# First version of a fused two-layer graph network kernel in direct Bass: on-chip row pointers, degree sorting, three GCN layers, edge-softmax layer, two layer norms

A Trainium2 kernel in raw Bass, reviewed for correctness before it was run.

## The reference

~~~python
import numpy as np
import jax
import jax.numpy as jnp
def _softmax(x, axis=-1):
    return jax.nn.softmax(x, axis=axis)
def _gelu(x):
    return jax.nn.gelu(x, approximate=True)
def _silu(x):
    return jax.nn.silu(x)
def _sigmoid(x):
    return jax.nn.sigmoid(x)
def _layernorm(x, axis=-1, eps=1e-05):
    m = jnp.mean(x, axis=axis, keepdims=True)
    v = jnp.var(x, axis=axis, keepdims=True)
    return (x - m) / jnp.sqrt(v + eps)
def _scatter_add(tgt, idx, src, axis=0):
    return tgt.at[idx].add(src)
def _segment_sum(src, seg, n):
    return jax.ops.segment_sum(src, seg, n)
kernel_name = 'mk_gnn_resnorm_d2_gnn_r32_90d917'
def setup_inputs(seed: int=0):
    np.random.seed(seed)
    _w = jnp.asarray
    def _rec_inputs():
        import jax
        import jax.numpy as jnp
        _gk = jax.random.key(seed)
        x = -0.0009044 + 1 * jax.random.normal(jax.random.fold_in(_gk, 1), (3125, 16), jnp.float32)
        _s = jax.random.randint(jax.random.fold_in(_gk, 2), (50000,), 0, 3125, jnp.int32)
        _d = jax.random.randint(jax.random.fold_in(_gk, 3), (50000,), 0, 3125, jnp.int32)
        _loop = jnp.arange(3125, dtype=jnp.int32)
        src = jnp.concatenate([_s, _d, _loop])
        dst = jnp.concatenate([_d, _s, _loop])
        _o = jnp.argsort(dst, stable=True)
        src = src[_o]
        dst = dst[_o]
        edge_attr_16 = -3.57403e-05 + 0.999761 * jax.random.normal(jax.random.fold_in(_gk, 12), (103125, 16), jnp.float32)
        return (x, src, dst, edge_attr_16)
    x, src, dst, edge_attr_16 = _rec_inputs()
    def _L0_gnn_setup():
        import jax, jax.numpy as jnp
        import numpy as np
        N_NODES = 3125
        N_EDGES = 100000
        FEAT = 16
        HID = 64
        key = jax.random.key(seed)
        ks = jax.random.split(key, 8)
        x = jax.random.normal(ks[0], (N_NODES, FEAT), dtype=jnp.float32)
        edge_index = jax.random.randint(ks[1], (2, N_EDGES), 0, N_NODES, dtype=jnp.int64)
        W1 = jax.random.normal(ks[2], (FEAT, HID), dtype=jnp.float32) * (1.0 / np.sqrt(FEAT))
        b1 = jax.random.normal(ks[3], (HID,), dtype=jnp.float32) * 0.01
        W2 = jax.random.normal(ks[4], (HID, HID), dtype=jnp.float32) * (1.0 / np.sqrt(HID))
        b2 = jax.random.normal(ks[5], (HID,), dtype=jnp.float32) * 0.01
        W3 = jax.random.normal(ks[6], (HID, FEAT), dtype=jnp.float32) * (1.0 / np.sqrt(HID))
        b3 = jax.random.normal(ks[7], (FEAT,), dtype=jnp.float32) * 0.01
        return {'x': x, 'edge_index': edge_index, 'W1': W1, 'b1': b1, 'W2': W2, 'b2': b2, 'W3': W3, 'b3': b3}
    _L0_gnn_all = _L0_gnn_setup()
    _L0_gnn_in = {k: v for k, v in _L0_gnn_all.items() if k in ('W1', 'b1', 'W2', 'b2', 'W3', 'b3')}
    del _L0_gnn_all
    def _L1_gnn_setup():
        import jax, jax.numpy as jnp
        import numpy as np
        N_NODES = 30000
        N_EDGES = 9375
        IN_FEATS = 16
        OUT_FEATS = 16
        EDGE_DIM = 16
        key = jax.random.key(seed)
        ks = jax.random.split(key, 8)
        feat = jax.random.normal(ks[0], (N_NODES, IN_FEATS), dtype=jnp.float32)
        efeat = jax.random.normal(ks[1], (N_EDGES, EDGE_DIM), dtype=jnp.float32)
        W_msg = jax.random.normal(ks[2], (EDGE_DIM, IN_FEATS * OUT_FEATS), dtype=jnp.float32) * 0.1
        b_msg = jnp.zeros((IN_FEATS * OUT_FEATS,), dtype=jnp.float32)
        W_attn = jax.random.normal(ks[3], (EDGE_DIM, IN_FEATS * OUT_FEATS), dtype=jnp.float32) * 0.1
        b_attn = jnp.zeros((IN_FEATS * OUT_FEATS,), dtype=jnp.float32)
        src = jax.random.randint(ks[4], (N_EDGES,), 0, N_NODES, dtype=jnp.int32)
        dst = jax.random.randint(ks[5], (N_EDGES,), 0, N_NODES, dtype=jnp.int32)
        return {'feat': feat, 'efeat': efeat, 'W_msg': W_msg, 'b_msg': b_msg, 'W_attn': W_attn, 'b_attn': b_attn, 'src': src, 'dst': dst}
    _L1_gnn_all = _L1_gnn_setup()
    _L1_gnn_in = {k: v for k, v in _L1_gnn_all.items() if k in ('W_msg', 'b_msg', 'W_attn', 'b_attn')}
    del _L1_gnn_all
    return {'x': x, 'src': src, 'dst': dst, 'edge_attr_16': edge_attr_16, 'L0_gnn_W1': _L0_gnn_in['W1'], 'L0_gnn_b1': _L0_gnn_in['b1'], 'L0_gnn_W2': _L0_gnn_in['W2'], 'L0_gnn_b2': _L0_gnn_in['b2'], 'L0_gnn_W3': _L0_gnn_in['W3'], 'L0_gnn_b3': _L0_gnn_in['b3'], 'L1_gnn_W_msg': _L1_gnn_in['W_msg'], 'L1_gnn_b_msg': _L1_gnn_in['b_msg'], 'L1_gnn_W_attn': _L1_gnn_in['W_attn'], 'L1_gnn_b_attn': _L1_gnn_in['b_attn']}
def reference(x, src, dst, edge_attr_16, L0_gnn_W1, L0_gnn_b1, L0_gnn_W2, L0_gnn_b2, L0_gnn_W3, L0_gnn_b3, L1_gnn_W_msg, L1_gnn_b_msg, L1_gnn_W_attn, L1_gnn_b_attn):
    import jax
    import jax.numpy as jnp
    def _L0_gnn_ref(x, edge_index, W1, b1, W2, b2, W3, b3):
        import jax, jax.numpy as jnp
        import numpy as np
        N_NODES = 3125
        N_EDGES = 100000
        FEAT = 16
        HID = 64
        N = x.shape[0]
        loops = jnp.arange(N, dtype=edge_index.dtype)
        row = jnp.concatenate([edge_index[0], loops])
        col = jnp.concatenate([edge_index[1], loops])
        deg = jax.ops.segment_sum(jnp.ones_like(col, dtype=x.dtype), col, num_segments=N)
        deg_inv_sqrt = jnp.where(deg > 0, jax.lax.rsqrt(jnp.maximum(deg, 1e-12)), 0.0)
        norm = deg_inv_sqrt[row] * deg_inv_sqrt[col]
        def gcn_layer(h, W, b):
            h = h @ W
            msg = norm[:, None] * h[row]
            agg = jax.ops.segment_sum(msg, col, num_segments=N)
            return agg + b
        h = jax.nn.relu(gcn_layer(x, W1, b1))
        h = jax.nn.relu(gcn_layer(h, W2, b2))
        return gcn_layer(h, W3, b3)
    def _L1_gnn_ref(feat, efeat, W_msg, b_msg, W_attn, b_attn, src, dst):
        import jax, jax.numpy as jnp
        import numpy as np
        N_NODES = 30000
        N_EDGES = 9375
        IN_FEATS = 16
        OUT_FEATS = 16
        EDGE_DIM = 16
        N, in_f = feat.shape
        E = efeat.shape[0]
        w_m = (efeat @ W_msg + b_msg).reshape(E, in_f, -1)
        w_a = (efeat @ W_attn + b_attn).reshape(E, in_f, -1)
        h_src = feat[src][:, :, None]
        e1 = w_m * h_src
        e2 = w_a * h_src
        seg_max = jax.ops.segment_max(e2, dst, num_segments=N)
        ex = jnp.exp(e2 - seg_max[dst])
        denom = jax.ops.segment_sum(ex, dst, num_segments=N)
        attn = ex / denom[dst]
        ft = jax.ops.segment_sum(e1 * attn, dst, num_segments=N)
        return ft.sum(axis=1)
    edge_index = jnp.stack([src, dst])
    x = _layernorm(x + _L0_gnn_ref(x, edge_index, L0_gnn_W1, L0_gnn_b1, L0_gnn_W2, L0_gnn_b2, L0_gnn_W3, L0_gnn_b3), axis=-1)
    x = _layernorm(x + _L1_gnn_ref(x, edge_attr_16, L1_gnn_W_msg, L1_gnn_b_msg, L1_gnn_W_attn, L1_gnn_b_attn, src, dst), axis=-1)
    return x
_drawn_inputs = setup_inputs
def setup_inputs(seed=0):
    import zlib
    import numpy as np
    out = dict(_drawn_inputs(seed))
    spreads = {'L1_gnn_b_msg': (0.0, 0.1), 'L1_gnn_b_attn': (0.0, 0.1)}
    factors = {'L0_gnn_W1': 6.361, 'L0_gnn_b1': 8.0, 'L0_gnn_b2': 8.0, 'L0_gnn_b3': 5.51}
    for name, (base, spread) in spreads.items():
        noise = np.random.default_rng([zlib.crc32(name.encode()), seed]).standard_normal(out[name].shape)
        drawn = base * np.exp(spread * noise) if base else spread * noise
        out[name] = jnp.asarray(drawn.astype(out[name].dtype))
    for name, factor in factors.items():
        out[name] = (out[name] * factor).astype(out[name].dtype)
    return out
~~~

## The kernel

A first version; none has passed the check yet.

The kernel turns the sorted `dst` list into row pointers on chip, sorts nodes by degree and walks pairs of 128-node tiles in levels of eight edge slots, so that each pair runs only as many levels as its largest degree needs. GCN layers gather neighbour rows, sum them per tile and then multiply by the weights, with a ones row carrying the bias. The edge-softmax layer rebuilds fp32-accurate edge weights from three-way bf16 splits. It runs an online softmax with a running peak and fade factor, overlapping Pool gathers, PE, ACT and DVE through counting semaphores.

~~~python
from contextlib import ExitStack
import concourse.bass as bass
from concourse import mybir
P = 128
F32 = mybir.dt.float32
BF16 = mybir.dt.bfloat16
I32 = mybir.dt.int32
ALU = mybir.AluOpType
ACT = mybir.ActivationFunctionType
AX_X = mybir.AxisListType.X
RMAX = bass.bass_isa.ReduceOp.max
N = 3125
E = 103125
FEAT = 16
HID = 64
CH = FEAT * FEAT
NT = -(-(N + 1) // P)
NT += NT % 2
NP = NT * P
NPAIR = NT // 2
PAD = NP
NB = -(-E // P)
SLOT = 8
EP = E + SLOT
FAR = 4096
CAP = 4000
TERMS = 6
KROWS = TERMS * FEAT + 4
MASKED = -1e30
EPS = 1e-5
def gnn_kernel(nc, x, src, dst, edge_attr, W1, b1, W2, b2, W3, b3, W_msg, b_msg, W_attn, b_attn, out):
    rec = nc.dram_tensor("node_records", [NP, 4], I32, kind="Internal").ap()
    key_row = nc.dram_tensor("key_row", [NP], F32, kind="Internal").ap()
    table = [nc.dram_tensor(f"table{i}", [PAD + 1, f], F32, kind="Internal").ap()
             for i, f in enumerate((FEAT, HID, HID, FEAT))]
    out_pad = nc.dram_tensor("out_pad", [NP, FEAT], F32, kind="Internal").ap()
    with ExitStack() as ctx:
        def sb(name, shape, dt=F32):
            return ctx.enter_context(nc.sbuf_tensor(name, shape, dt))
        def sem(name):
            return ctx.enter_context(nc.semaphore(name))
        ident = sb("ident", [P, P])
        identb = sb("identb", [P, P], BF16)
        ones_row = sb("ones_row", [1, P])
        slot_no = sb("slot_no", [P, 2, SLOT])
        node_i = sb("node_i", [P, NT + 1], I32)
        node_f = sb("node_f", [P, NT + 1])
        firsts_i = sb("firsts_i", [1, NB], I32)
        firsts_r = sb("firsts_r", [1, NB])
        firsts = sb("firsts", [P, NB])
        junk = sb("junk", [P, NP])
        key_all = sb("key_all", [P, NP])
        blk_f = sb("blk_f", [P, NT + 1])
        blk_i = sb("blk_i", [P, NT + 1], I32)
        dst_blk = sb("dst_blk", [P, NT + 1, P], I32)
        below = sb("below", [P, NT + 1])
        rowptr = sb("rowptr", [P, NT + 1])
        deg_n = sb("deg_n", [P, NT])
        key = sb("key", [P, NT])
        rank_f = sb("rank_f", [P, NT])
        rank_i = sb("rank_i", [P, NT], I32)
        rec_n = sb("rec_n", [P, NT, 4], I32)
        rec_p = sb("rec_p", [P, NT, 4], I32)
        ids = sb("ids", [P, NT], I32)
        start_p = sb("start_p", [P, NT], I32)
        deg_p = sb("deg_p", [P, NT])
        has_edge = sb("has_edge", [P, NT])
        dinv = sb("dinv", [P, NT])
        deg_max = sb("deg_max", [P, NT])
        lev_f = sb("lev_f", [1, NPAIR])
        lev_i = sb("lev_i", [1, NPAIR], I32)
        levels = sb("levels", [1, NPAIR + 1], I32)
        lev_sum = sb("lev_sum", [1, 1])
        one_col = sb("one_col", [P, 1])
        eps_col = sb("eps_col", [P, 1])
        xp = sb("xp", [P, NT, FEAT])
        gfeat = sb("gfeat", [P, NT, HID])
        agg = sb("agg", [P, NT, HID])
        part = [sb(f"part{h}", [P, HID]) for h in range(2)]
        z = sb("z", [P, 2, HID])
        zT = sb("zT", [HID + 1, 2 * P])
        wb = [sb("w1b", [FEAT + 1, HID]), sb("w2b", [HID + 1, HID]), sb("w3b", [HID + 1, FEAT])]
        x1 = sb("x1", [P, NT, FEAT])
        cen = sb("cen", [P, NT, FEAT])
        sq = sb("sq", [P, NT, FEAT])
        stat = sb("stat", [P, NT])
        pad_row = sb("pad_row", [1, 2 * HID])
        cursor = sb("cursor", [P, 2], I32)
        remain = sb("remain", [P, 2])
        src_run = [sb(f"src_run{h}", [P, SLOT], I32) for h in range(2)]
        src_rel = sb("src_rel", [P, 2, SLOT])
        used_slot = sb("used_slot", [P, 2, SLOT])
        slot_idx = sb("slot_idx", [P, 2 * SLOT], I32)
        nbr = [sb(f"nbr{h}", [P, SLOT * HID]) for h in range(2)]
        attr = [sb(f"attr{h}", [P, SLOT * FEAT]) for h in range(2)]
        hole = [sb(f"hole{h}", [P, SLOT]) for h in range(2)]
        wf = sb("wf", [P, 2 * CH])
        wres = sb("wres", [P, 2 * CH])
        wsplit = sb("wsplit", [FEAT, 3, 2 * CH], BF16)
        bsplit = sb("bsplit", [1, 3, 2 * CH], BF16)
        bf = sb("bf", [1, 2 * CH])
        bres = sb("bres", [1, 2 * CH])
        mask_w = sb("mask_w", [1, 2 * CH], BF16)
        wk = sb("wk", [KROWS, 2 * CH], BF16)
        terms = [sb(f"terms{h}", [P, SLOT, KROWS], BF16) for h in range(2)]
        res1 = sb("res1", [P, SLOT, FEAT])
        termsT = [sb(f"termsT{h}", [KROWS, SLOT * P], BF16) for h in range(2)]
        e2 = [sb(f"e2{h}", [P, SLOT, CH]) for h in range(2)]
        exm = [sb(f"exm{h}", [P, SLOT, 2 * CH]) for h in range(2)]
        e1 = sb("e1", [P, SLOT, CH])
        cmax = sb("cmax", [P, CH])
        peak = [sb(f"peak{h}", [P, CH]) for h in range(2)]
        mdiff = sb("mdiff", [P, CH])
        fade = [sb(f"fade{h}", [P, CH]) for h in range(2)]
        acc = [sb(f"acc{h}", [P, 2, CH]) for h in range(2)]
        rden = sb("rden", [P, CH])
        ratio = sb("ratio", [P, CH])
        ft = sb("ft", [P, FEAT])
        x2 = sb("x2", [P, NT, FEAT])
        bank = [ctx.enter_context(nc.psum_tensor(f"bank{i}", [P, 512], F32)) for i in range(2)]
        pw = ctx.enter_context(nc.psum_tensor("pw", [P, 4, 512], F32))
        pt = ctx.enter_context(nc.psum_tensor("pt", [P, SLOT * P], BF16))
        psum_acc = ctx.enter_context(nc.psum_tensor("psum_acc", [P, 2 * CH], F32))
        s_in = sem("s_in")
        s_wk = sem("s_wk")
        s_const = sem("s_const")
        s_frow = sem("s_frow")
        s_fbc = sem("s_fbc")
        s_blk = sem("s_blk")
        s_dblk = sem("s_dblk")
        s_key = sem("s_key")
        s_keyd = sem("s_keyd")
        s_keyb = sem("s_keyb")
        s_rank = sem("s_rank")
        s_recd = sem("s_recd")
        s_recp = sem("s_recp")
        s_place = sem("s_place")
        s_dmax = sem("s_dmax")
        s_lev = sem("s_lev")
        s_sqrt_in = sem("s_sqrt_in")
        s_sqrt = sem("s_sqrt")
        s_xp = sem("s_xp")
        s_wsp = sem("s_wsp")
        s_pads = sem("s_pads")
        s_padz = sem("s_padz")
        s_g = sem("s_g")
        s_tab = sem("s_tab")
        s_z = sem("s_z")
        s_zt = sem("s_zt")
        s_ztc = sem("s_ztc")
        s_mm = sem("s_mm")
        s_h = sem("s_h")
        s_pool = sem("s_pool")
        s_srun = sem("s_srun")
        c_srun = sem("c_srun")
        c_nbr = [sem(f"c_nbr{h}") for h in range(2)]
        c_nbr_free = [sem(f"c_nbr_free{h}") for h in range(2)]
        s_nbr = [sem(f"s_nbr{h}") for h in range(2)]
        s_nbr_free = [sem(f"s_nbr_free{h}") for h in range(2)]
        s_attr = [sem(f"s_attr{h}") for h in range(2)]
        s_attr_free = [sem(f"s_attr_free{h}") for h in range(2)]
        s_hole = sem("s_hole")
        s_hi = sem("s_hi")
        s_mid = sem("s_mid")
        s_r1 = sem("s_r1")
        s_lo = sem("s_lo")
        s_tT = sem("s_tT")
        s_tTc = sem("s_tTc")
        s_w = sem("s_w")
        s_wfree = sem("s_wfree")
        s_d = sem("s_d")
        s_ex = sem("s_ex")
        s_md = sem("s_md")
        s_fade = sem("s_fade")
        s_p = sem("s_p")
        s_sum = sem("s_sum")
        s_accd = sem("s_accd")
        s_var = sem("s_var")
        s_std = sem("s_std")
        s_x2 = sem("s_x2")
        s_out = sem("s_out")
        GCN_TABLES = (0, 1, 2)
        FIN = (FEAT, HID, HID)
        FOUT = (HID, HID, FEAT)
        src_rows = src.rearrange("(e a) -> e a", a=1)
        dst_blocks = dst.rearrange("(b p) -> b p", p=P)
        block = ctx.enter_context(nc.Block())
        @block.sync
        def _(sp):
            sp.dma_start(firsts_i[:], dst_blocks[:, 0:1].rearrange("b a -> a b"), allow_slow_non_contiguous=True).then_inc(s_in, 16)
            sp.dma_start(wb[0][0:FEAT, :], W1).then_inc(s_in, 16)
            sp.dma_start(wb[0][FEAT:FEAT + 1, :], b1.rearrange("(a n) -> a n", a=1)).then_inc(s_in, 16)
            sp.dma_start(wb[1][0:HID, :], W2).then_inc(s_in, 16)
            sp.dma_start(wb[1][HID:HID + 1, :], b2.rearrange("(a n) -> a n", a=1)).then_inc(s_in, 16)
            sp.dma_start(wb[2][0:HID, :], W3).then_inc(s_in, 16)
            sp.dma_start(wb[2][HID:HID + 1, :], b3.rearrange("(a n) -> a n", a=1)).then_inc(s_in, 16)
            sp.dma_start(wf[0:FEAT, 0:CH], W_attn).then_inc(s_in, 16)
            sp.dma_start(wf[0:FEAT, CH:2 * CH], W_msg).then_inc(s_in, 16)
            sp.dma_start(bf[:, 0:CH], b_attn.rearrange("(a n) -> a n", a=1)).then_inc(s_in, 16)
            sp.dma_start(bf[:, CH:2 * CH], b_msg.rearrange("(a n) -> a n", a=1)).then_inc(s_in, 16)
            sp.wait_ge(s_padz, 1)
            for i in range(3):
                f = table[i].shape[1]
                sp.dma_start(table[i][PAD:PAD + 1, :], pad_row[:, 0:f]).then_inc(s_pads, 16)
            sp.dma_start(table[3][PAD:PAD + 1, :], pad_row[:, HID:HID + FEAT]).then_inc(s_pads, 16)
            sp.wait_ge(s_wsp, 1)
            for t, k in enumerate((0, 1, 2, 0, 1, 0)):
                sp.dma_start(wk[t * FEAT:(t + 1) * FEAT, :], wsplit[:, k, :]).then_inc(s_wk, 16)
            for k in range(3):
                sp.dma_start(wk[TERMS * FEAT + k:TERMS * FEAT + k + 1, :], bsplit[:, k, :]).then_inc(s_wk, 16)
            sp.dma_start(wk[KROWS - 1:KROWS, :], mask_w[:]).then_inc(s_wk, 16)
            sp.wait_ge(s_key, 1)
            sp.dma_start(key_row.rearrange("(p t) -> p t", p=P), key[:]).then_inc(s_keyd, 16)
            sp.wait_ge(s_keyd, 16)
            sp.dma_start(key_all[:], key_row.rearrange("(a n) -> a n", a=1).broadcast_to([P, NP])).then_inc(s_keyb, 16)
            sp.wait_ge(s_recd, 16 * NT)
            sp.dma_start(rec_p[:], rec.rearrange("(t p) c -> p t c", p=P)).then_inc(s_recp, 16)
            sp.wait_ge(s_x2, 1)
            sp.wait_ge(s_out, 16 * NT)
            sp.dma_start(out, out_pad[0:N, :]).then_inc(s_out, 16)
            sp.wait_ge(s_out, 16 * NT + 16)
            sp.wait_ge(s_pads, 64)
        @block.gpsimd
        def _(pool):
            pool.memset(ident[:], 0.0)
            pool.memset(identb[:], 0.0)
            pool.memset(ones_row[:], 1.0)
            pool.iota(node_i[:], pattern=[[1, NT + 1]], base=0, channel_multiplier=NT)
            pool.iota(slot_no[:], pattern=[[0, 2], [1, SLOT]], base=0, channel_multiplier=0,
                      allow_small_or_imprecise_dtypes=True)
            pool.drain()
            for m in (ident, identb):
                pool.affine_select(out=m[:], in_=m[:], compare_op=ALU.not_equal, fill=1.0, base=0,
                                   pattern=[[-1, P]], channel_multiplier=1)
            pool.drain().then_inc(s_const, 1)
            pool.wait_ge(s_blk, 1)
            for t in range(NT + 1):
                pool.indirect_dma_start(dst_blk[:, t, :], None, dst_blocks,
                                        bass.IndirectOffsetOnAxis(ap=blk_i[:, t:t + 1], axis=0)).then_inc(s_dblk, 16)
            pool.wait_ge(s_rank, 1)
            for t in range(NT):
                pool.indirect_dma_start(rec, bass.IndirectOffsetOnAxis(ap=rank_i[:, t:t + 1], axis=0),
                                        rec_n[:, t, :], None).then_inc(s_recd, 16)
            pool.wait_ge(s_place, 1)
            pool.partition_all_reduce(deg_max[:], deg_p[:], P, RMAX).then_inc(s_dmax, 1)
            for t in range(NT):
                pool.indirect_dma_start(xp[:, t, :], None, x,
                                        bass.IndirectOffsetOnAxis(ap=ids[:, t:t + 1], axis=0)).then_inc(s_xp, 16)
            def write_table(k, rows, f):
                pool.wait_ge(s_g, k + 1)
                for t in range(NT):
                    pool.indirect_dma_start(table[k], bass.IndirectOffsetOnAxis(ap=ids[:, t:t + 1], axis=0),
                                            rows[:, t, 0:f], None).then_inc(s_tab, 16)
                pool.wait_ge(s_tab, 16 * NT * (k + 1))
            step = pool.alloc_register("pool_step")
            settle = pool.alloc_register("pool_settle")
            def wait(s, value):
                pool.wait_ge(s, value)
                pool.reg_mov(settle, 0)
            def run_gather(dst_tile, table_ap, h, signal):
                pool.indirect_dma_start(dst_tile[:], None, table_ap,
                                        bass.IndirectOffsetOnAxis(ap=cursor[:, h:h + 1], axis=0)).then_inc(signal, 16)
            def start_pair(q):
                pool.tensor_copy(cursor[:], start_p[:, bass.ds(q * 2, 2)])
                pool.tensor_copy(remain[:], deg_p[:, bass.ds(q * 2, 2)])
                pool.drain()
            def slot_indices(srun_signal, srun_value):
                pool.tensor_tensor(used_slot[:], remain[:].unsqueeze(2).broadcast_to([P, 2, SLOT]), slot_no[:],
                                   ALU.subtract)
                pool.drain()
                pool.tensor_scalar(used_slot[:], used_slot[:], 0.0, 1.0, ALU.max, ALU.min)
                wait(srun_signal, srun_value)
                for h in range(2):
                    pool.tensor_scalar(src_rel[:, h, :], src_run[h][:], float(PAD), None, ALU.subtract)
                pool.drain()
                pool.tensor_tensor(src_rel[:], src_rel[:], used_slot[:], ALU.mult)
                pool.drain()
                pool.tensor_scalar(slot_idx[:], src_rel[:].rearrange("p h s -> p (h s)"), float(PAD), None, ALU.add)
                pool.tensor_scalar(cursor[:], cursor[:], float(SLOT), float(E), ALU.add, ALU.min)
                pool.tensor_scalar(remain[:], remain[:], float(SLOT), None, ALU.subtract)
            def row_gathers(k, f, h, signal):
                for j in range(SLOT):
                    c = h * SLOT + j
                    pool.indirect_dma_start(nbr[h][:, j * f:(j + 1) * f], None, table[k],
                                            bass.IndirectOffsetOnAxis(ap=slot_idx[:, c:c + 1], axis=0)
                                            ).then_inc(signal, 16)
            pool.reg_mov(step, 0)
            pool.wait_ge(s_lev, 1)
            pool.wait_ge(s_pads, 64)
            for k in range(3):
                write_table(k, gfeat, FIN[k])
                with pool.Fori(0, NPAIR) as q:
                    n = pool.value_load(levels[0:1, bass.ds(q, 1)], min_val=1, max_val=E)
                    start_pair(q)
                    with pool.Fori(0, n) as _level:
                        g = pool.snap(step, min_val=0, max_val=1 << 16)
                        for h in range(2):
                            run_gather(src_run[h], src_rows, h, c_srun)
                        slot_indices(c_srun, g * 32 + 32)
                        pool.drain()
                        for h in range(2):
                            wait(c_nbr_free[h], g + 1)
                            row_gathers(k, FIN[k], h, c_nbr[h])
                        pool.reg_add(step, step, 1)
            write_table(3, x1, FEAT)
            pool.reg_mov(step, 0)
            with pool.Fori(0, NPAIR) as q:
                n = pool.value_load(levels[0:1, bass.ds(q, 1)], min_val=1, max_val=E)
                start_pair(q)
                with pool.Fori(0, n) as _level:
                    g = pool.snap(step, min_val=0, max_val=1 << 16)
                    for h in range(2):
                        run_gather(src_run[h], src_rows, h, s_srun)
                    for h in range(2):
                        wait(s_attr_free[h], g + 1)
                        run_gather(attr[h], edge_attr, h, s_attr[h])
                    slot_indices(s_srun, g * 32 + 32)
                    for h in range(2):
                        pool.tensor_scalar(hole[h][:], used_slot[:, h, :], -1.0, 1.0, ALU.mult, ALU.add)
                    pool.drain().then_inc(s_hole, 1)
                    for h in range(2):
                        wait(s_nbr_free[h], g + 1)
                        row_gathers(3, FEAT, h, s_nbr[h])
                    pool.reg_add(step, step, 1)
            g = pool.snap(step, min_val=0, max_val=1 << 16)
            wait(s_attr_free[0], g + 1)
            run_gather(attr[0], edge_attr, 0, s_attr[0])
            pool.nop().then_inc(s_hole, 1)
            pool.wait_ge(s_x2, 1)
            for t in range(NT):
                pool.indirect_dma_start(out_pad, bass.IndirectOffsetOnAxis(ap=ids[:, t:t + 1], axis=0),
                                        x2[:, t, :], None).then_inc(s_out, 16)
            pool.wait_ge(s_out, 16 * NT)
        @block.tensor
        def _(pe):
            pe.wait_ge(s_const, 1)
            pe.wait_ge(s_frow, 1)
            half = NB // 2
            for i in range(2):
                mm = pe.matmul(bank[i][:, 0:half], ones_row[:], firsts_r[:, i * half:(i + 1) * half],
                               start=True, stop=True)
            mm.then_inc(s_fbc, 1)
            step = pe.alloc_register("pe_step")
            pe.reg_mov(step, 0)
            pe.wait_ge(s_in, 16 * 11)
            for k in range(3):
                with pe.Fori(0, NPAIR) as _q:
                    g = pe.snap(step, min_val=0, max_val=1 << 12)
                    pe.wait_ge(s_z, g + 1)
                    for h in range(2):
                        mm = pe.transpose(bank[0][0:FIN[k], h * P:(h + 1) * P], z[:, h, 0:FIN[k]], ident[:])
                    mm.then_inc(s_zt, 1)
                    pe.wait_ge(s_ztc, g + 1)
                    pe.wait_ge(s_h, g + 1)
                    for h in range(2):
                        mm = pe.matmul(bank[1][:, h * HID:h * HID + FOUT[k]], zT[0:FIN[k] + 1, h * P:(h + 1) * P],
                                       wb[k][:], start=True, stop=True)
                    mm.then_inc(s_mm, 1)
                    pe.reg_add(step, step, 1)
            def turn(h, v):
                pe.wait_ge(s_lo, v)
                pe.wait_ge(s_tTc, v)
                for j in range(SLOT):
                    mm = pe.transpose(pt[0:KROWS, j * P:(j + 1) * P], terms[h][:, j, :], identb[:])
                mm.then_inc(s_tT, 1)
            def product(h, m, value):
                for i in range(2):
                    pe.wait_ge(s_wfree, value + i)
                    for j in range(4 * i, 4 * i + 4):
                        mm = pe.matmul(pw[:, 2 * i + j % 4 // 2, (j % 2) * CH:(j % 2 + 1) * CH],
                                       termsT[h][:, j * P:(j + 1) * P], wk[:, m * CH:(m + 1) * CH],
                                       start=True, stop=True)
                    mm.then_inc(s_w, 1)
            def sums(h, v):
                pe.wait_ge(s_p, v)
                pe.wait_ge(s_accd, v)
                for j in range(SLOT):
                    mm = pe.matmul(psum_acc[:], ident[:], exm[h][:, j, :], start=(j == 0), stop=(j == SLOT - 1))
                mm.then_inc(s_sum, 1)
            pe.wait_ge(s_wk, 16 * (TERMS + 4))
            pe.reg_mov(step, 0)
            turn(0, 1)
            pe.wait_ge(s_tTc, 2)
            product(0, 0, 1)
            total = pe.value_load(levels[0:1, NPAIR:NPAIR + 1], min_val=1, max_val=1 << 16)
            with pe.Fori(0, total) as _s:
                g = pe.snap(step, min_val=0, max_val=1 << 16)
                for h in range(2):
                    product(h, 1, g * 8 + 4 * h + 3)
                    turn(1 - h, g * 2 + h + 2)
                    pe.wait_ge(s_tTc, g * 2 + h + 3)
                    product(1 - h, 0, g * 8 + 4 * h + 5)
                    sums(h, g * 2 + h + 1)
                pe.reg_add(step, step, 1)
        @block.scalar
        def _(act):
            act.wait_ge(s_sqrt_in, 1)
            act.activation(dinv[:], deg_p[:], ACT.Sqrt, bias=one_col[:]).then_inc(s_sqrt, 1)
            step = act.alloc_register("act_step")
            act.reg_mov(step, 0)
            for k in range(3):
                with act.Fori(0, NPAIR) as _q:
                    g = act.snap(step, min_val=0, max_val=1 << 12)
                    act.wait_ge(s_zt, g + 1)
                    act.copy(zT[0:FIN[k], :], bank[0][0:FIN[k], 0:2 * P]).then_inc(s_ztc, 1)
                    act.reg_add(step, step, 1)
            act.wait_ge(s_var, 1)
            act.activation(stat[:], stat[:], ACT.Sqrt, bias=eps_col[:]).then_inc(s_std, 1)
            def high(h, value):
                act.wait_ge(s_attr[h], value)
                act.copy(terms[h][:, :, 0:3 * FEAT].rearrange("p s (t f) -> p s t f", t=3),
                         attr[h][:].rearrange("p (s f) -> p s f", s=SLOT).unsqueeze(2)
                         .broadcast_to([P, SLOT, 3, FEAT])).then_inc(s_hi, 1)
            def middle(h, v):
                act.wait_ge(s_r1, v)
                act.copy(terms[h][:, :, 3 * FEAT:5 * FEAT].rearrange("p s (t f) -> p s t f", t=2),
                         res1[:].unsqueeze(2).broadcast_to([P, SLOT, 2, FEAT])).then_inc(s_mid, 1)
            def turned(h, v):
                act.wait_ge(s_tT, v)
                act.copy(termsT[h][:], pt[0:KROWS, :]).then_inc(s_tTc, 1)
            act.sem_inc(s_tTc, 1)
            act.reg_mov(step, 0)
            high(0, 16)
            middle(0, 1)
            turned(0, 1)
            total = act.value_load(levels[0:1, NPAIR:NPAIR + 1], min_val=1, max_val=1 << 16)
            with act.Fori(0, total) as _s:
                g = act.snap(step, min_val=0, max_val=1 << 16)
                for h in range(2):
                    high(1 - h, g * 16 + 16 + 16 * h)
                    act.wait_ge(s_md, g * 2 + h + 1)
                    act.activation(fade[h][:], mdiff[:], ACT.Exp).then_inc(s_fade, 1)
                    act.wait_ge(s_d, g * 2 + h + 1)
                    act.wait_ge(s_sum, g * 2 + h + 1)
                    act.activation(exm[h][:, :, 0:CH], e2[h][:], ACT.Exp).then_inc(s_ex, 1)
                    middle(1 - h, g * 2 + h + 2)
                    turned(1 - h, g * 2 + h + 2)
                act.reg_add(step, step, 1)
            act.wait_ge(s_var, 2)
            act.activation(stat[:], stat[:], ACT.Sqrt, bias=eps_col[:]).then_inc(s_std, 1)
        @block.vector
        def _(dve):
            dve.memset(pad_row[:, 0:HID], 0.0)
            dve.memset(pad_row[:, HID:2 * HID], 1.0).then_inc(s_padz, 1)
            dve.memset(one_col[:], 1.0)
            dve.memset(eps_col[:], EPS)
            dve.memset(zT[:], 1.0)
            dve.memset(mask_w[:, 0:CH], MASKED)
            dve.memset(mask_w[:, CH:2 * CH], 0.0)
            for h in range(2):
                dve.memset(terms[h][:, :, TERMS * FEAT:KROWS], 1.0)
            for s in (*c_nbr_free, *s_attr_free, *s_nbr_free, s_h, s_accd):
                dve.sem_inc(s, 1)
            for s in (s_wfree, s_sum):
                dve.sem_inc(s, 2)
            dve.wait_ge(s_in, 16 * 11)
            dve.tensor_copy(firsts_r[:], firsts_i[:]).then_inc(s_frow, 1)
            for full, rest, part3 in ((wf[0:FEAT, :], wres[0:FEAT, :], wsplit), (bf[:], bres[:], bsplit)):
                dve.tensor_copy(part3[:, 0, :], full)
                dve.drain()
                dve.tensor_tensor(rest, full, part3[:, 0, :], ALU.subtract)
                dve.drain()
                dve.tensor_copy(part3[:, 1, :], rest)
                dve.drain()
                dve.tensor_tensor(part3[:, 2, :], rest, part3[:, 1, :], ALU.subtract)
            dve.drain().then_inc(s_wsp, 1)
            dve.wait_ge(s_const, 1)
            dve.tensor_copy(node_f[:], node_i[:])
            dve.wait_ge(s_fbc, 1)
            half = NB // 2
            for i in range(2):
                dve.tensor_copy(firsts[:, i * half:(i + 1) * half], bank[i][:, 0:half])
            dve.drain()
            for t in range(NT + 1):
                dve.tensor_scalar(junk[:, 0:NB], firsts[:], node_f[:, t:t + 1], 0.0, ALU.is_lt, ALU.add,
                                  accum_out=blk_f[:, t:t + 1])
            dve.drain()
            dve.tensor_scalar(blk_f[:], blk_f[:], -1.0, 0.0, ALU.add, ALU.max)
            dve.drain()
            dve.tensor_copy(blk_i[:], blk_f[:]).then_inc(s_blk, 1)
            dve.wait_ge(s_dblk, 16 * (NT + 1))
            for t in range(NT + 1):
                dve.tensor_scalar(junk[:, 0:P], dst_blk[:, t, :], node_f[:, t:t + 1], 0.0, ALU.is_lt, ALU.add,
                                  accum_out=below[:, t:t + 1])
            dve.drain()
            dve.scalar_tensor_tensor(out=rowptr[:], in0=blk_f[:], scalar=float(P), in1=below[:],
                                     op0=ALU.mult, op1=ALU.add)
            dve.drain()
            dve.tensor_tensor(deg_n[:], rowptr[:, 1:NT + 1], rowptr[:, 0:NT], ALU.subtract)
            dve.drain()
            dve.tensor_scalar(key[:], deg_n[:], float(CAP), 4096.0, ALU.min, ALU.mult)
            dve.drain()
            dve.tensor_tensor(key[:], key[:], node_f[:, 0:NT], ALU.subtract)
            dve.drain()
            dve.tensor_scalar(key[:], key[:], float(NP - 1), None, ALU.add)
            dve.drain().then_inc(s_key, 1)
            dve.tensor_copy(rec_n[:, :, 0], node_i[:, 0:NT])
            dve.tensor_copy(rec_n[:, :, 1], rowptr[:, 0:NT])
            dve.tensor_copy(rec_n[:, :, 2], deg_n[:])
            dve.tensor_copy(rec_n[:, :, 3], deg_n[:])
            dve.wait_ge(s_keyb, 16)
            for t in range(NT):
                dve.tensor_scalar(junk[:], key_all[:], key[:, t:t + 1], 0.0, ALU.is_gt, ALU.add,
                                  accum_out=rank_f[:, t:t + 1])
            dve.drain()
            dve.tensor_copy(rank_i[:], rank_f[:])
            dve.drain().then_inc(s_rank, 1)
            dve.wait_ge(s_recp, 16)
            dve.tensor_copy(ids[:], rec_p[:, :, 0])
            dve.tensor_copy(start_p[:], rec_p[:, :, 1])
            dve.tensor_copy(deg_p[:], rec_p[:, :, 2])
            dve.drain().then_inc(s_sqrt_in, 1)
            dve.drain().then_inc(s_place, 1)
            dve.tensor_scalar(has_edge[:], deg_p[:], 1.0, None, ALU.min)
            dve.wait_ge(s_dmax, 1)
            dm = deg_max[0:1, :].rearrange("a (q h) -> a q h", h=2)
            dve.tensor_tensor(lev_f[:, 0:NPAIR], dm[:, :, 0], dm[:, :, 1], ALU.max)
            dve.drain()
            dve.tensor_scalar(lev_f[:, 0:NPAIR], lev_f[:, 0:NPAIR], float(SLOT - 1), float(SLOT), ALU.add, ALU.max)
            dve.drain()
            dve.tensor_copy(lev_i[:], lev_f[:])
            dve.drain()
            dve.tensor_scalar(levels[:, 0:NPAIR], lev_i[:], SLOT.bit_length() - 1, None, ALU.logical_shift_right)
            dve.drain()
            dve.tensor_copy(lev_f[:], levels[:, 0:NPAIR])
            dve.drain()
            dve.tensor_reduce(lev_sum[:], lev_f[:], AX_X, ALU.add)
            dve.drain()
            dve.tensor_copy(levels[:, NPAIR:NPAIR + 1], lev_sum[:])
            dve.drain().then_inc(s_lev, 1)
            dve.wait_ge(s_sqrt, 1)
            dve.reciprocal(dinv[:], dinv[:])
            dve.wait_ge(s_xp, 16 * NT)
            dve.drain()
            dve.tensor_tensor(gfeat[:, :, 0:FEAT], xp[:], dinv[:].unsqueeze(2).broadcast_to([P, NT, FEAT]), ALU.mult)
            dve.drain().then_inc(s_g, 1)
            step = dve.alloc_register("dve_step")
            pair = dve.alloc_register("dve_pair")
            dve.reg_mov(step, 0)
            dve.reg_mov(pair, 0)
            for k in range(3):
                f, fo = FIN[k], FOUT[k]
                dve.memset(agg[:], 0.0)
                dve.drain()
                with dve.Fori(0, NPAIR) as q:
                    n = dve.value_load(levels[0:1, bass.ds(q, 1)], min_val=1, max_val=E)
                    with dve.Fori(0, n) as _level:
                        g = dve.snap(step, min_val=0, max_val=1 << 16)
                        for h in range(2):
                            dve.wait_ge(c_nbr[h], g * 16 * SLOT + 16 * SLOT)
                            dve.tensor_reduce(part[h][:, 0:f], nbr[h][:, 0:SLOT * f]
                                              .rearrange("p (s f) -> p f s", s=SLOT), AX_X, ALU.add
                                              ).then_inc(c_nbr_free[h], 1)
                        dve.drain()
                        for h in range(2):
                            at = agg[:, bass.ds(q * 2 + h, 1), 0:f]
                            dve.tensor_tensor(at, at, part[h][:, 0:f].unsqueeze(1), ALU.add)
                        dve.drain()
                        dve.reg_add(step, step, 1)
                with dve.Fori(0, NPAIR) as q:
                    g = dve.snap(pair, min_val=0, max_val=1 << 12)
                    tiles = bass.ds(q * 2, 2)
                    dve.tensor_tensor(z[:, :, 0:f], agg[:, tiles, 0:f], gfeat[:, tiles, 0:f], ALU.add)
                    dve.drain()
                    dve.tensor_tensor(z[:, :, 0:f], z[:, :, 0:f],
                                      dinv[:, tiles].unsqueeze(2).broadcast_to([P, 2, f]), ALU.mult
                                      ).then_inc(s_z, 1)
                    dve.wait_ge(s_mm, g + 1)
                    for h in range(2):
                        res = bank[1][:, h * HID:h * HID + fo]
                        if k < 2:
                            op = dve.tensor_scalar(gfeat[:, bass.ds(q * 2 + h, 1), :].rearrange("p a f -> p (a f)"), res, 0.0,
                                                   dinv[:, bass.ds(q * 2 + h, 1)], ALU.max, ALU.mult)
                        else:
                            op = dve.tensor_tensor(x1[:, bass.ds(q * 2 + h, 1), :].rearrange("p a f -> p (a f)"), res,
                                                   xp[:, bass.ds(q * 2 + h, 1), :].rearrange("p a f -> p (a f)"), ALU.add)
                    op.then_inc(s_h, 1)
                    dve.reg_add(pair, pair, 1)
                if k < 2:
                    dve.drain().then_inc(s_g, 1)
            def layernorm(v, count):
                wide = [P, NT, FEAT]
                dve.drain()
                dve.tensor_reduce(stat[:], v[:], AX_X, ALU.add)
                dve.drain()
                dve.tensor_scalar(stat[:], stat[:], 1.0 / FEAT, None, ALU.mult)
                dve.drain()
                dve.tensor_tensor(v[:], v[:], stat[:].unsqueeze(2).broadcast_to(wide), ALU.subtract)
                dve.drain()
                dve.tensor_tensor(sq[:], v[:], v[:], ALU.mult)
                dve.drain()
                dve.tensor_reduce(stat[:], sq[:], AX_X, ALU.add)
                dve.drain()
                dve.tensor_scalar(stat[:], stat[:], 1.0 / FEAT, None, ALU.mult).then_inc(s_var, 1)
                dve.wait_ge(s_std, count)
                dve.reciprocal(stat[:], stat[:])
                dve.drain()
                dve.tensor_tensor(v[:], v[:], stat[:].unsqueeze(2).broadcast_to(wide), ALU.mult)
            layernorm(x1, 1)
            dve.drain().then_inc(s_g, 1)
            def rest_one(h, hole_value, v):
                dve.wait_ge(s_hole, hole_value)
                dve.wait_ge(s_hi, v)
                dve.tensor_copy(terms[h][:, :, KROWS - 1:KROWS].rearrange("p s a -> p (s a)"), hole[h][:])
                dve.tensor_tensor(res1[:], attr[h][:].rearrange("p (s f) -> p s f", s=SLOT),
                                  terms[h][:, :, 0:FEAT], ALU.subtract).then_inc(s_r1, 1)
                dve.drain().then_inc(s_attr_free[h], 1)
            def rest_two(h, v):
                dve.wait_ge(s_mid, v)
                dve.tensor_tensor(terms[h][:, :, 5 * FEAT:6 * FEAT], res1[:], terms[h][:, :, 3 * FEAT:4 * FEAT],
                                  ALU.subtract)
                dve.drain().then_inc(s_lo, 1)
            def scaled(to, h, value):
                for i in range(2):
                    dve.wait_ge(s_w, value + i)
                    h_src = nbr[h][:, 4 * i * FEAT:(4 * i + 4) * FEAT].unsqueeze(2)
                    dve.tensor_tensor(to[:, 4 * i:4 * i + 4, :].rearrange("p s (i o) -> p (s i) o", o=FEAT),
                                      pw[:, 2 * i:2 * i + 2, :].rearrange("p b (s i o) -> p (b s i) o", s=2, o=FEAT),
                                      h_src.broadcast_to([P, 4 * FEAT, FEAT]), ALU.mult).then_inc(s_wfree, 1)
            def accumulate(h, v):
                dve.wait_ge(s_sum, v)
                dve.tensor_tensor(acc[h][:], acc[h][:], fade[h][:].unsqueeze(1).broadcast_to([P, 2, CH]), ALU.mult)
                dve.drain()
                dve.tensor_tensor(acc[h][:].rearrange("p a c -> p (a c)"), acc[h][:].rearrange("p a c -> p (a c)"),
                                  psum_acc[:], ALU.add)
                dve.drain().then_inc(s_accd, 1)
            dve.reg_mov(step, 0)
            rest_one(0, 1, 1)
            rest_two(0, 1)
            with dve.Fori(0, NPAIR) as q:
                n = dve.value_load(levels[0:1, bass.ds(q, 1)], min_val=1, max_val=E)
                for h in range(2):
                    dve.memset(peak[h][:], -3e38)
                    dve.memset(acc[h][:], 0.0)
                dve.drain()
                with dve.Fori(0, n) as level:
                    g = dve.snap(step, min_val=0, max_val=1 << 16)
                    for h in range(2):
                        dve.wait_ge(s_nbr[h], g * 16 * SLOT + 16 * SLOT)
                        scaled(e2[h], h, g * 8 + 4 * h + 1)
                        dve.drain()
                        dve.tensor_reduce(cmax[:], e2[h][:].rearrange("p s c -> p c s"), AX_X, ALU.max)
                        dve.drain()
                        dve.tensor_tensor(cmax[:], cmax[:], peak[h][:], ALU.max)
                        dve.drain()
                        dve.tensor_tensor(mdiff[:], peak[h][:], cmax[:], ALU.subtract).then_inc(s_md, 1)
                        dve.tensor_tensor(e2[h][:], e2[h][:], cmax[:].unsqueeze(1).broadcast_to([P, SLOT, CH]),
                                          ALU.subtract).then_inc(s_d, 1)
                        dve.drain()
                        dve.tensor_copy(peak[h][:], cmax[:])
                        rest_one(1 - h, g + 1 + h, g * 2 + h + 2)
                        scaled(e1, h, g * 8 + 4 * h + 3)
                        dve.drain().then_inc(s_nbr_free[h], 1)
                        rest_two(1 - h, g * 2 + h + 2)
                        if h == 0:
                            with dve.If(level > 0):
                                accumulate(1, g * 2 + 2)
                        else:
                            accumulate(0, g * 2 + 3)
                        dve.wait_ge(s_ex, g * 2 + h + 1)
                        dve.tensor_tensor(exm[h][:, :, CH:2 * CH], e1[:], exm[h][:, :, 0:CH], ALU.mult)
                        dve.drain().then_inc(s_p, 1)
                    dve.reg_add(step, step, 1)
                g = dve.snap(step, min_val=1, max_val=1 << 16)
                accumulate(1, g * 2 + 2)
                for h in range(2):
                    tile = bass.ds(q * 2 + h, 1)
                    dve.reciprocal(rden[:], acc[h][:, 0, :])
                    dve.drain()
                    dve.tensor_tensor(ratio[:], acc[h][:, 1, :], rden[:], ALU.mult)
                    dve.drain()
                    dve.tensor_reduce(ft[:], ratio[:].rearrange("p (i o) -> p o i", o=FEAT), AX_X, ALU.add)
                    dve.drain()
                    dve.tensor_scalar(ft[:], ft[:], has_edge[:, tile], None, ALU.mult)
                    dve.drain()
                    dve.tensor_tensor(x2[:, tile, :].rearrange("p a f -> p (a f)"), ft[:],
                                      x1[:, tile, :].rearrange("p a f -> p (a f)"), ALU.add)
                    dve.drain()
            layernorm(x2, 2)
            dve.drain().then_inc(s_x2, 1)
_INS = ['x', 'src', 'dst', 'edge_attr_16', 'L0_gnn_W1', 'L0_gnn_b1', 'L0_gnn_W2', 'L0_gnn_b2', 'L0_gnn_W3',
        'L0_gnn_b3', 'L1_gnn_W_msg', 'L1_gnn_b_msg', 'L1_gnn_W_attn', 'L1_gnn_b_attn']
_PADDED = {'x': (NP, 0), 'src': (EP, 0), 'dst': (NB * P, FAR), 'edge_attr_16': (EP, 0)}
def kernel(**inputs):
    import numpy as _np
    import concourse.bacc as _bacc
    from concourse import mybir as _mybir
    from concourse.bass_utils import run_bass_kernel_spmd as _run
    nc = _bacc.Bacc("TRN2", target_bir_lowering=False, num_devices=1)
    arrays, args = {}, []
    for name in _INS:
        a = _np.ascontiguousarray(inputs[name])
        if name in _PADDED:
            rows, value = _PADDED[name]
            full = _np.full((rows,) + a.shape[1:], value, a.dtype)
            full[:a.shape[0]] = a
            a = full
        arrays[f"in_{name}_dram"] = a
        args.append(nc.dram_tensor(f"in_{name}_dram", a.shape, _mybir.dt.from_np(a.dtype), kind="ExternalInput").ap())
    args.append(nc.dram_tensor("out_0_dram", (N, FEAT), F32, kind="ExternalOutput").ap())
    gnn_kernel(nc, *args)
    r = _run(nc, [arrays], core_ids=[0])
    return r.results[0]["out_0_dram"]
~~~

## The check

The check is the build for the chip, then a run in the instruction-level simulator with its race detector on. The run must end, and the outputs must be finite and agree with the reference within bounds. The ways it can end:

A. it passes
B. a data race: two accesses to the same memory (SBUF, PSUM or DRAM) that nothing orders, a PSUM bank conflict among them
C. a semaphore race: a wait that different increments can meet, or an increment or clear that is not ordered with a wait and can change what the wait sees
D. deadlock or hang: instructions wait on each other for ever, whether the build finds the cycle, the simulator stops, or the run times out
E. NaN or inf turns up in an output or on the way
F. wrong values: finite, but they differ from the reference by more than the check allows
G. a read of memory that was never written or still holds another tile's data, or an access out of bounds
H. the build refuses the kernel: no space, an operand or instruction that the hardware rules do not allow, or a check of the builder such as low-precision accumulation
I. the chip stops the program with an error

## The review, before the run

**Space.** SBUF sums to about 178 KB per partition. PSUM is `bank` 2 + `pw` 4 + `pt` 1 + `psum_acc` 1 = 8 banks. There are 64 semaphores. All three fit.

**Row pointers and sort.** NT=26, NP=3328, NB=806. Row pointer 3328 gives 805·128+85 = 103125 = E, which is correct. Keys stay far below 2^24 and are unique, so `rank_i` is a permutation and every `rec`, `table` and `out_pad` row is written. The second self-loop of the reference is covered by `bias=one_col[:]` and by adding `gfeat` into `z`.

**GCN handshakes.** `s_z`, `s_zt`, `s_ztc`, `s_mm` and `s_h` each advance once per pair over 39 pairs. `s_h` starts at 1, so `pe.wait_ge(s_h, g + 1)` protects `bank[1]`. `c_nbr[h]` gains 128 per level and is waited at `g * 16 * SLOT + 16 * SLOT`; the next gathers wait for `c_nbr_free`. `s_g` reaches 1, 2, 3, 4 for the four `write_table` calls. About 61 levels per pass puts `c_nbr` near 23,400.

**Attention counts**, with n = 2g+h+1:
- `s_wfree` starts at 2. `product(h, 1, 8g+4h+3)` waits for the e2 reads and `product(1-h, 0, 8g+4h+5)` for the e1 reads. `s_w` matches.
- `s_sum` starts at 2. Sum n brings it to n+2, and `accumulate` waits for 2g+3 (h=0) or 2g+2 (h=1, one step late). The post-loop call replaces the one skipped by `dve.If(level > 0)`, so `s_accd` keeps one increment per sum.
- ACT waits `s_sum` ≥ 2g+h+1 before refilling `exm[h]`, so its previous reader has finished.
- `s_hole` and `s_attr[0]` need one extra increment for the last `rest_one(0, …)`. The trailing `run_gather` and `pool.nop()` supply it.

Following the order on each engine found no cycle. Pool raises `s_hole` before it waits on `s_nbr_free`, which is what `rest_one(0, g+2)` needs.

**Reuse in flight.** `fade`, `mdiff`, `res1`, `terms`, `termsT`, `pt`, `hole` and `attr` each have a transitive wait before rewriting. For example, `hole` is rewritten only after both `s_attr_free` waits. DVE and Pool read-after-write steps have drains between them.

**Semaphore sharing.** Waits on shared DMA semaphores ask for the full total. SP adds to `s_out` only after seeing 416, so Pool's wait for 416 stays unambiguous.

**Numerics and bounds.** Hole slots read the ones row at PAD and get −1e30; −3e38 minus a peak stays finite; padding nodes give finite values times `has_edge` = 0. Cursors are clamped to E, and eight rows end exactly at EP. All 100 columns of `terms` are written. The six product terms give close to fp32 accuracy. The (i, o) layout matches the reference reshape.

**Least trusted: Pool index tiles.** `slot_idx` is rewritten in level g+1 before `s_nbr_free` (or `c_nbr_free`) shows that level g's row gathers have landed. In the attention loop, `cursor` is advanced after waiting on `s_srun` only, while the `attr` gathers use the same cursor. This holds if indices are read during descriptor generation. The Trainium skill's GPSIMD Engine Reference says Q7 cores generate these descriptors, and the drains in `slot_indices` sit between the gathers and the rewrite. If the checker treats the index read as part of the asynchronous transfer, this is a race.

**Second doubt.** `run_gather` takes eight rows' worth of elements per index from a table whose row is one element (`src_rows`) or 16 (`edge_attr`). It needs the builder to take the run length from the destination. The EP padding shows the window is intended. Unsynchronised scatters into one DRAM tensor also need concrete row tracking; the rows are distinct.

Chances: A 54%, B 16%, C 3%, D 4%, E 2%, F 6%, G 4%, H 10%, I 1%.

Forecast: A

## The result

The version failed with a data race.

~~~text
RaceCondition: Single-core race (core 0)
WRITE(junk) without proper synchronization with prior op WRITE(junk) which is DVE instruction #22, but this WRITE is only synchronized with DVE instructions through #21.
Prior Instruction I-1623 : DVE TensorScalarPtr out=[dt.float32@junk_set:[[3328, 128], [1, 806]], dt.float32@blk_f_set:[[27, 128], [1, 1]]] in=[dt.float32@firsts_set:[[806, 128], [1, 806]], dt.float32@node_f_set:[[27, 128], [1, 1]], 0] op0=AluOpType.is_lt reverse0=False op1=AluOpType.add reverse1=False apply_transpose=False is_tensor_scalar_addr=False is_scalar_tensor_tensor=False is_tensor_tensor_scan=False negate_second_output=False 
Current Instruction I-1624 : DVE TensorScalarPtr out=[dt.float32@junk_set:[[3328, 128], [1, 806]], dt.float32@blk_f_set+1:[[27, 128], [1, 1]]] in=[dt.float32@firsts_set:[[806, 128], [1, 806]], dt.float32@node_f_set+1:[[27, 128], [1, 1]], 0] op0=AluOpType.is_lt reverse0=False op1=AluOpType.add reverse1=False apply_transpose=False is_tensor_scalar_addr=False is_scalar_tensor_tensor=False is_tensor_tensor_scan=False negate_second_output=False 
~~~

## The repair

A later version passed the same check. Against the failing version:

~~~diff
--- before.py
+++ after.py
@@ -152,6 +152,8 @@
         s_h = sem("s_h")
         s_pool = sem("s_pool")
         s_srun = sem("s_srun")
+        s_settled = sem("s_settled")
+        s_settled_pe = sem("s_settled_pe")
         c_srun = sem("c_srun")
         c_nbr = [sem(f"c_nbr{h}") for h in range(2)]
         c_nbr_free = [sem(f"c_nbr_free{h}") for h in range(2)]
@@ -179,6 +181,7 @@
         s_std = sem("s_std")
         s_x2 = sem("s_x2")
         s_out = sem("s_out")
+        s_final = sem("s_final")
         GCN_TABLES = (0, 1, 2)
         FIN = (FEAT, HID, HID)
         FOUT = (HID, HID, FEAT)
@@ -217,8 +220,8 @@
             sp.dma_start(rec_p[:], rec.rearrange("(t p) c -> p t c", p=P)).then_inc(s_recp, 16)
             sp.wait_ge(s_x2, 1)
             sp.wait_ge(s_out, 16 * NT)
-            sp.dma_start(out, out_pad[0:N, :]).then_inc(s_out, 16)
-            sp.wait_ge(s_out, 16 * NT + 16)
+            sp.dma_start(out, out_pad[0:N, :]).then_inc(s_final, 16)
+            sp.wait_ge(s_final, 16)
             sp.wait_ge(s_pads, 64)
         @block.gpsimd
         def _(pool):
@@ -253,10 +256,9 @@
                                             rows[:, t, 0:f], None).then_inc(s_tab, 16)
                 pool.wait_ge(s_tab, 16 * NT * (k + 1))
             step = pool.alloc_register("pool_step")
-            settle = pool.alloc_register("pool_settle")
             def wait(s, value):
                 pool.wait_ge(s, value)
-                pool.reg_mov(settle, 0)
+                pool.sem_inc(s_settled, 1)
             def run_gather(dst_tile, table_ap, h, signal):
                 pool.indirect_dma_start(dst_tile[:], None, table_ap,
                                         bass.IndirectOffsetOnAxis(ap=cursor[:, h:h + 1], axis=0)).then_inc(signal, 16)
@@ -347,6 +349,7 @@
                 with pe.Fori(0, NPAIR) as _q:
                     g = pe.snap(step, min_val=0, max_val=1 << 12)
                     pe.wait_ge(s_z, g + 1)
+                    pe.sem_inc(s_settled_pe, 1)
                     for h in range(2):
                         mm = pe.transpose(bank[0][0:FIN[k], h * P:(h + 1) * P], z[:, h, 0:FIN[k]], ident[:])
                     mm.then_inc(s_zt, 1)
@@ -474,6 +477,7 @@
             for t in range(NT + 1):
                 dve.tensor_scalar(junk[:, 0:NB], firsts[:], node_f[:, t:t + 1], 0.0, ALU.is_lt, ALU.add,
                                   accum_out=blk_f[:, t:t + 1])
+                dve.drain()
             dve.drain()
             dve.tensor_scalar(blk_f[:], blk_f[:], -1.0, 0.0, ALU.add, ALU.max)
             dve.drain()
@@ -482,6 +486,7 @@
             for t in range(NT + 1):
                 dve.tensor_scalar(junk[:, 0:P], dst_blk[:, t, :], node_f[:, t:t + 1], 0.0, ALU.is_lt, ALU.add,
                                   accum_out=below[:, t:t + 1])
+                dve.drain()
             dve.drain()
             dve.scalar_tensor_tensor(out=rowptr[:], in0=blk_f[:], scalar=float(P), in1=below[:],
                                      op0=ALU.mult, op1=ALU.add)
@@ -502,6 +507,7 @@
             for t in range(NT):
                 dve.tensor_scalar(junk[:], key_all[:], key[:, t:t + 1], 0.0, ALU.is_gt, ALU.add,
                                   accum_out=rank_f[:, t:t + 1])
+                dve.drain()
             dve.drain()
             dve.tensor_copy(rank_i[:], rank_f[:])
             dve.drain().then_inc(s_rank, 1)
~~~

## Which parts matter

Each of these was run through the same check:

- the repair without its part at lines 350 to 350 (from `for h in range(2):`) of the failing version: passed the check
- only the part of the repair at lines 155 to 155 (from `c_srun = sem("c_srun")`) of the failing version: failed with a data race, as before
- only the part of the repair at lines 182 to 182 (from `GCN_TABLES = (0, 1, 2)`) of the failing version: failed with a data race, as before
- only the part of the repair at lines 477 to 477 (from `dve.drain()`) of the failing version: failed with a data race, as before
- only the part of the repair at lines 485 to 505 (from `dve.drain()`) of the failing version: failed with a data race, as before
- the repair without its part at lines 477 to 477 (from `dve.drain()`) of the failing version: failed with a data race, as before

## Why

**The fault.** Three DVE loops use `junk` as a throw-away elementwise output, because only `accum_out` is wanted. The first to execute is `dve.tensor_scalar(junk[:, 0:NB], firsts[:], node_f[:, t:t + 1], 0.0, ALU.is_lt, ALU.add, accum_out=blk_f[:, t:t + 1])`. Each trip writes the same 806 columns of `junk`. No drain and no wait stands between one trip and the next; the next `dve.drain()` comes after the loop.

**How the message arises.** The prior instruction writes `blk_f_set` and the current one writes `blk_f_set+1`, so they are trips t = 0 and t = 1. The `blk_f` columns differ, so that output does not conflict. The `junk` ranges are identical, and `junk` is the name reported.

The instruction number agrees with the code if drains, waits and semaphore increments are left out of the count:
- nine memsets: two on `pad_row`, then `one_col`, `eps_col`, `zT`, two on `mask_w`, two on `terms`;
- the `firsts_r` copy is 10;
- the two split groups of four operations reach 18;
- the `node_f` copy is 19;
- the two `firsts` copies are 20 and 21.

Trip t = 0 is then number 22. The drain before the loop covers everything through 21. Trip t = 1 has passed no later drain, so it is "only synchronized with DVE instructions through #21". On DVE, sharing the engine and a program order does not count as ordering for this checker.

**The other two loops.** `junk[:, 0:P]` with `accum_out=below[...]` and `junk[:]` with `accum_out=rank_f[...]` have the same shape: one repeated output and no drain between trips. They run 27 and 26 times.

**What removes it.** A `dve.drain()` at the end of each trip orders each write of `junk` before the next. The runs decide as follows:
- The repair without its part at line 477 fails with a data race, so the drain in the first loop is necessary.
- The part at line 477 alone also fails with a data race, so it is not enough.
- The part at lines 485 to 505 alone fails, as expected with the first loop still open.

The natural reading is that all three drains are needed, since the same write-after-write would be met in the next loop. The three drains without the rest of the repair is not run.

**Cure or silence.** `junk` is never read anywhere in the kernel, and the accumulator columns are distinct. The drains order a conflict whose outcome no value depends on. They answer the checker's complaint and, as far as the code shows, do not change a result.

**Unrelated lines.** Leaving out `pe.sem_inc(s_settled_pe, 1)` still passes, so that line is not needed. The declarations at lines 155 and 182 alone change nothing.

**Not settled.** No run isolates the replacement of `pool.reg_mov(settle, 0)` by `pool.sem_inc(s_settled, 1)`, or the separate `s_final` for the last store. Either may answer a second complaint that the first race hid, or may be unneeded. The texts of the failing part runs are not printed, so which pair each reported is not shown.

## On a chip

No harm follows from this pair of writes on a chip as far as the code shows: `junk` is only ever an output, and each trip's `accum_out` has its own column, so the order of the discarded writes cannot reach a result. That rests on the code; nothing shown ran on a chip.

## The review in hindsight

The gap shows at "DVE and Pool read-after-write steps have drains between them." No run contradicts that sentence, but it covers read-after-write only, and the review says nothing of write-after-write between two DVE instructions. The list under "Reuse in flight" names `fade`, `mdiff`, `res1`, `terms`, `termsT`, `pt`, `hole` and `attr`, but not `junk`, which three loops rewrite on every trip with no drain between trips.

Two things in the code would have shown it. The loop over `range(NT + 1)` writes `junk[:, 0:NB]` each trip and its body holds no drain. Nearly every dependent DVE pair elsewhere carries one, a sign that program order alone was not to be relied on.

The 16% for a race was argued from `slot_idx` and `cursor` being rewritten under Pool gathers. The passing version keeps those rewrites and gathers and adds no wait between them, so that doubt was not borne out, and neither was the one about `run_gather`'s element run. The arithmetic on row pointers and handshake counts is not contradicted by any run.

## What to carry to other kernels

In direct Bass under this race detector, check write-after-write on the same engine as well as read-after-write: two back-to-back DVE instructions with the same output need a drain, or a wait on the first one's completion, between them. Discard outputs beside `accum_out` are the easy ones to overlook, because nobody reads them. Search for every loop that reuses one scratch tile and order all of them, since a fix to the first loop alone still failed with a data race here.
